# A change to a kernel

A Trainium2 kernel in raw Bass. Each change is traced through the code before it is run; then its result is given, and at the end why.

## The inputs

From the reference program:

~~~python
kernel_name = 'mk_vit_tower_d2_tok_img256_r4_19ad4b'
~~~

The reference program's inputs, by name, type and shape:

~~~text
x: float32 [2, 64, 64, 64]
L0_tok_conv1_w: float32 [16, 64]
L0_tok_conv1_b: float32 [16]
L0_tok_bn_gamma: float32 [16]
L0_tok_bn_beta: float32 [16]
L0_tok_bn_mean: float32 [16]
L0_tok_bn_var: float32 [16]
L0_tok_conv2_w: float32 [9, 16]
L0_tok_conv2_b: float32 [9]
L0_attn_Wq: float32 [64, 64]
L0_attn_bq: float32 [64]
L0_attn_Wk: float32 [64, 64]
L0_attn_bk: float32 [64]
L0_attn_Wv: float32 [64, 64]
L0_attn_bv: float32 [64]
L0_attn_beta: float32 [2]
L0_ffn_Wr: float32 [64, 8]
L0_ffn_W1s: float32 [64, 256]
L0_ffn_b1s: float32 [256]
L0_ffn_W2s: float32 [256, 64]
L0_ffn_b2s: float32 [64]
L0_ffn_W1p: float32 [8, 64, 256]
L0_ffn_b1p: float32 [8, 256]
L0_ffn_W2p: float32 [8, 256, 64]
L0_ffn_b2p: float32 [8, 64]
L1_attn_Wqkv: float32 [64, 192]
L1_attn_bqkv: float32 [192]
L1_ffn_ln1_w: float32 [64]
L1_ffn_ln2_w: float32 [64]
L1_ffn_wq: float32 [64, 64]
L1_ffn_wk: float32 [32, 64]
L1_ffn_wv: float32 [32, 64]
L1_ffn_wo: float32 [64, 64]
L1_ffn_router_w: float32 [8, 64]
L1_ffn_w1: float32 [8, 170, 64]
L1_ffn_w2: float32 [8, 64, 170]
L1_ffn_w3: float32 [8, 170, 64]
~~~

## The kernel

This version passes the check below. Parts that the changes do not touch are left out, as marked.

~~~python
from contextlib import ExitStack
import numpy as np
import concourse.bass as bass
from concourse import mybir
ALU = mybir.AluOpType
ACT = mybir.ActivationFunctionType
F32 = mybir.dt.float32
BF16 = mybir.dt.bfloat16
AX = mybir.AxisListType
P = 128
B = 2
C = 64
S = 64
N = C * S
NT = N // P
T = B * NT
QB = 512
NQ = N // QB
SUB = QB // P
# ... lines 20 to 24 left out
NH, NKV, HD = 4, 2, 16
# ... lines 26 to 33 left out
    def sem(name):
        taken.append(nc.alloc_semaphore(prefix + name))
        return taken[-1]
    return sem
def involution_stage(nc, t, H):
# ... lines 39 to 41 left out
    with ExitStack() as ctx:
        sb = lambda n, s, d=F32: ctx.enter_context(nc.sbuf_tensor(n, s, d))
        ps = lambda n, s, d=F32: ctx.enter_context(nc.psum_tensor(n, s, d))
        sem = stage_semaphores(nc, ctx, "")
# ... lines 46 to 67 left out
        with nc.Block() as block:
            @block.sync
            def _(sp):
# ... lines 71 to 75 left out
                for im in range(B):
                    for i in (1, 0, 2):
                        if im == 0:
                            sp.wait_ge(zeroed[i], 1)
                        for half_p in range(2):
                            lo, hi = max(0, 1 - i), min(S, S + 1 - i)
                            src = t["x_rows"][half_p * S + lo + i - 1:half_p * S + hi + i - 1, im]
                            sp.dma_start(rows[i][half_p * S + lo:half_p * S + hi, im, :, 1:S + 1],
                                         src).then_inc(rows_in[im], 16)
# ... lines 85 to 168 left out
def norm_stage(nc, name, H, XT, ident, centred, eps, gain=None, U=None, parts=None):
    turns = U is None
    G = 16
    NG = T // G
    with ExitStack() as ctx:
        sb = lambda n, s, d=F32: ctx.enter_context(nc.sbuf_tensor(name + n, s, d))
        sem = stage_semaphores(nc, ctx, name)
# ... lines 176 to 178 left out
        tr_ps = [ctx.enter_context(nc.psum_tensor(f"{name}tr_ps{i}", [C, G // 4, QB], F32)) for i in range(2)]
# ... lines 180 to 184 left out
        tokens = lambda g: slice(g * G * P, (g + 1) * G * P)
        with nc.Block() as block:
            @block.vector
            def _(dve):
                n = 0
                for g in range(NG + 2 if parts else NG + 1):
                    k = g % 2
                    if g < NG:
# ... lines 193 to 205 left out
                    if 0 < g <= NG:
# ... lines 207 to 220 left out
                        src = xc[:, k, :, :] if centred else H[:, (g - 1) * G:g * G, :]
                        dst = xc[:, k, :, :] if U is None else U[:, (g - 1) * G:g * G, :]
                        dve.tensor_tensor(dst, src,
# ... lines 224 to 239 left out
            def _(act):
                def copy_out(g):
                    act.wait_ge(transposed, g + 1)
                    out = parts[1][0:C, tokens(g)] if parts else XT[:, tokens(g)]
                    src = tr_ps[g % 2][:, :, :].rearrange("c a q -> c (a q)")
                    if gain is None:
                        act.activation(out, src, ACT.Copy).then_inc(xt_ready, 1)
                    else:
                        act.activation(out, src, ACT.Copy, scale=gain).then_inc(xt_ready, 1)
                    if parts:
                        act.wait_ge(rest_ready, g + 1)
                        act.activation(parts[0][0:C, tokens(g)], rest[:, :], ACT.Copy).then_inc(mid_ready, 1)
                for g in range(NG + 1):
                    if g < NG:
# ... lines 254 to 257 left out
                        src = xc[:, g % 2, :, :] if centred else H[:, g * G:(g + 1) * G, :]
                        act.activation(sq[:, g % 2, :, :], src, ACT.Square).then_inc(sq_ready, 1)
# ... lines 260 to 264 left out
            def _(pe):
                for g in range(NG if turns else 0):
# ... lines 267 to 273 left out
            if parts:
                @block.gpsimd
                def _(pool):
                    for g in range(NG):
                        pool.wait_ge(xt_ready, g + 1)
                        pool.tensor_copy(parts[0][C:2 * C, tokens(g)], parts[1][0:C, tokens(g)]).then_inc(copied, 1)
M_ROW = 96
class AttentionShape:
    def __init__(self, causal, heads):
        self.causal, self.heads = causal, heads
        self.rows = heads * SUB
# ... lines 285 to 287 left out
        self.pv_units = NKV if causal else 1
# ... lines 289 to 297 left out
    def _max_tiles(self, q):
        out = []
        for h in range(self.heads):
# ... lines 301 to 305 left out
    def _units(self, q):
        if not self.causal:
            return [(((0, 2 * u), (0, 2 * u + 1)), 0, False) for u in range(NT // 2)]
        return [(((2 * g, k), (2 * g + 1, k)), max(0, k - SUB * q) * P, k >= SUB * q)
                for k in range(SUB * (q + 1)) for g in range(NKV)]
# ... lines 311 to 314 left out
    def _schedule(self):
# ... lines 316 to 322 left out
        while f < NQ * SUB:
# ... lines 324 to 383 left out
            else:
                steps.append(("f",) + divmod(f, SUB))
                t += (C + 1) * self.heads * 4 * col
# ... lines 387 to 390 left out
def attention_core(nc, ctx, name, sh, H, ident, identb, QT, KT, max_operands, V, mask, fin_rhs, ones):
    sb = lambda n, s, d=F32: ctx.enter_context(nc.sbuf_tensor(name + n, s, d))
    ps = lambda n, s, d=F32: ctx.enter_context(nc.psum_tensor(name + n, s, d))
    sem = stage_semaphores(nc, ctx, name + "core_")
    dt = QT.dtype
    heads, rows, halves, mr = sh.heads, sh.rows, sh.halves, sh.m_rows
    turn = ident if dt == F32 else identb
    per = rows // halves
    NP, PU = sh.probs_bufs, sh.pv_units
    k_exp = M_ROW + mr
    exp_ps = [ps(f"exp_ps{i}", [P, 2, QB]) for i in range(2)]
    max_ps = [ps(f"max_ps{i}", [P, QB]) for i in range(2)]
# ... lines 403 to 409 left out
    total = sb("total", [P, 2, 2, QB]) if heads == 1 else None
    rec = sb("rec", [P, heads])
    scaled = sb("scaled", [P, 2, heads, C]) if heads > 1 else None
# ... lines 413 to 421 left out
    turned = fin_ps[0:mr, :] if dt == F32 else fin_ps[0:mr, :].bitcast(BF16)
    def tensor(pe, im):
        turned_before = read_before = 0
        for step, j, i in sh.steps:
            q = sh.order[j]
            if step == "m":
                h, s, c, keys, diagonal = sh.max_tiles[j][i]
                n = sh.max_first[j] + i
                q0 = q * QB + s * P
                if n >= 2:
                    pe.wait_ge(max_read, im * sh.max_all + n - 1)
                for a, (qs, ks, k_rows) in enumerate(max_operands):
                    mm = pe.matmul(max_ps[n % 2][:, 0:keys], qs[0:k_rows, h, q0:q0 + P],
                                   ks[0:k_rows, sh.kv(h), c * QB:c * QB + keys], start=(a == 0),
                                   stop=a == len(max_operands) - 1 and not diagonal)
                if diagonal:
                    mm = pe.matmul(max_ps[n % 2][:, keys - P:keys], identb[:, :], mask[:, 0, :],
                                   start=False, stop=True)
                mm.then_inc(max_mm, 1)
            elif step == "u":
# ... lines 442 to 447 left out
                for a, (h, k) in enumerate(pair):
                    mm = pe.matmul(exp_ps[n % 2][:, a, c0:QB], KT[0:k_exp, sh.kv(h), k * P:(k + 1) * P],
                                   QT[0:k_exp, h, q * QB + c0:(q + 1) * QB], start=True, stop=not diagonal)
                    if diagonal:
                        mm = pe.matmul(exp_ps[n % 2][:, a, c0:c0 + P], identb[:, :], mask[:, 1, :],
                                       start=False, stop=True)
                mm.then_inc(exp_mm, 1)
            elif step == "p":
# ... lines 456 to 458 left out
                for u in range(i * PU, (i + 1) * PU):
                    pair, c0, _ = sh.units[j][u]
                    n = sh.unit_first[j] + u
                    for a, (h, k) in enumerate(pair):
                        row = sh.sum_rows * (h if sh.causal else a)
                        mm = pe.matmul(o_ps[row:row + sh.sum_rows, c0:QB], V[:, k, sh.kv(h), :],
# ... lines 465 to 467 left out
            elif step == "n":
# ... lines 469 to 473 left out
                for k in range(per):
                    mm = pe.transpose(turned[:, k * P:(k + 1) * P], nm_p[:, i * per + k, :], turn[:, :])
                mm.then_inc(nm_turned, 1)
                turned_before += 1
            elif step == "f":
# ... lines 479 to 485 left out
                if heads == 1:
# ... lines 487 to 493 left out
    def scalar(act, im):
        for step, j, i in sh.steps:
            if step == "u":
# ... lines 497 to 499 left out
                if n >= NP:
                    act.wait_ge(pv_mm, im * sh.pv_all + (n - NP) // PU + 1)
                    if heads == 1:
                        block_no, unit = divmod(n - NP, unit_steps + 1)
                        act.wait_ge(total_step, im * total_all + block_no * unit_steps + max(unit, 1))
                act.activation(probs[:, n % NP, :, c0:QB], exp_ps[n % 2][:, :, c0:QB],
                               ACT.Exp).then_inc(exp_done, 1)
            elif step == "o":
# ... lines 508 to 510 left out
                act.activation(sums[:, :], o_ps[:, :], ACT.Copy).then_inc(o_copied, 1)
    def vector(dve, im):
# ... lines 513 to 518 left out
        for step, j, i in sh.steps:
            q = sh.order[j]
            if step == "m":
# ... lines 522 to 524 left out
                dve.tensor_reduce(mx[:, h * SUB + s, c:c + 1], max_ps[n % 2][:, 0:keys], AX.X,
                                  ALU.max).then_inc(max_read, 1)
            elif step == "c":
                dve.wait_ge(max_read, im * sh.max_all + sh.max_first[j + 1])
                tiles = mx[:, :, 0:sh.chunks(q)]
                if mr == 1:
                    dve.tensor_reduce(nm_p[:, :, 0], tiles, AX.X, ALU.max, negate=True).then_inc(nm_ready, 1)
                    dve.wait_ge(nm_ready, im * NQ + j + 1)
                else:
                    own_step(dve.tensor_reduce(nm[:, 0, :], tiles, AX.X, ALU.max, negate=True))
# ... lines 535 to 539 left out
            elif step == "n":
                dve.wait_ge(nm_turned, im * n_all + j * halves + i + 1)
                hs = slice(i * heads // halves, (i + 1) * heads // halves)
                dve.tensor_copy(QT[M_ROW:M_ROW + mr, hs, q * QB:(q + 1) * QB],
                                turned[:, 0:per * P].rearrange("m (h t) -> m h t", t=QB)
                                ).then_inc(nm_rows, 1)
            elif step == "f":
                n = j * SUB + i
                dve.wait_ge(fin_mm, im * f_all + n + 1)
                fin = fin_ps[:, 0:heads * (C + 1)].rearrange("p (h c) -> p h c", h=heads)
                own_step(dve.reciprocal(rec[:, :], fin[:, :, C]))
                if heads == 1:
# ... lines 552 to 554 left out
                else:
                    dve.wait_ge(head_step, (im * f_all + n + 1) * 3)
                    dve.tensor_tensor(scaled[:, n % 2, :, :], fin[:, :, 0:C],
                                      rec[:, :].unsqueeze(2).broadcast_to([P, heads, C]),
# ... lines 559 to 589 left out
    return tensor, scalar, vector, sum_of_units if heads == 1 else heads_onto_h, head_step, exp_ps, max_ps
def attention0_stage(nc, t, H, XT, ident, identb):
    sh = AttentionShape(causal=False, heads=1)
    with ExitStack() as ctx:
        sb = lambda n, s, d=F32: ctx.enter_context(nc.sbuf_tensor("at0_" + n, s, d))
        sem = stage_semaphores(nc, ctx, "at0_")
        QT, KT = sb("QT", [P, 1, N]), sb("KT", [P, 1, N])
        V = sb("V", [P, NT, 1, C])
# ... lines 598 to 602 left out
        xb = sb("x_image", [C, N])
# ... lines 604 to 607 left out
        tensor, scalar, vector, sum_of_units, _, exp_ps, max_ps = attention_core(
            nc, ctx, "at0_", sh, H, ident, identb, QT, KT,
            [(QM[0], KM[0], P), (QM[1], KM[1], C + 16)], V, None, fin_rhs[:, :], ones[:, :])
        w_in, x_in, zeroed, table_in = sem("w_in"), sem("x_in"), sem("zeroed"), sem("table_in")
        qk_mm, k_ready, q_ready, v_mm, v_ready = (sem("qk_mm"), sem("k_ready"), sem("q_ready"),
                                                  sem("v_mm"), sem("v_ready"))
# ... lines 614 to 617 left out
        with nc.Block() as block:
            @block.sync
            def _(sp):
                for im in range(B):
                    if im:
                        sp.wait_ge(v_mm, im * VG)
                    sp.dma_start(xb[:, :], XT[:, im * N:(im + 1) * N]).then_inc(x_in, 16)
                    if im == 0:
                        sp.dma_start(w[:, :], t["at0_w"]).then_inc(w_in, 16)
                        for half in (0, C):
                            sp.dma_start(bias[half:half + C, :], t["at0_b"]).then_inc(w_in, 16)
                            sp.dma_start(fin_rhs[half:half + C, :], t["ident"][0:C, 0:C]).then_inc(w_in, 16)
                        sp.dma_start(beta[C:C + 4, :], t["at0_beta"]).then_inc(w_in, 16)
                        sp.dma_start(bv[:, :], t["at0_bv"].broadcast_to([P, C])).then_inc(w_in, 16)
                        sp.wait_ge(zeroed, 2)
                        sp.dma_start(QT[C:C + 4, 0, :], t["at0_table"]).then_inc(table_in, 16)
                        sp.dma_start(KT[C:C + 4, 0, :], t["at0_table"]).then_inc(table_in, 16)
# ... lines 635 to 637 left out
                        for dst, src in ((rows(q_rows, 1), rows(q_rows, 0)), (rows(q_rows, 2), table_low[0][C:C + 4, :]),
# ... lines 639 to 641 left out
                            sp.dma_start(dst, src).then_inc(table_done, 16)
            @block.gpsimd
            def _(pool):
                pool.memset(QT[C:M_ROW, 0, :], 0.0).then_inc(zeroed, 1)
                pool.wait_ge(zeroed, 1)
                pool.memset(KT[C:M_ROW, 0, :], 0.0).then_inc(zeroed, 1)
                pool.wait_ge(zeroed, 2)
                pool.memset(KT[M_ROW:M_ROW + 1, 0, :], 1.0).then_inc(zeroed, 1)
# ... lines 650 to 654 left out
            def _(pe):
                pe.wait_ge(w_in, 16 * 7)
                pe.wait_ge(zeroed, 4)
                pe.wait_ge(beta_ready, 1)
                pe.wait_ge(table_done, 16 * 6)
                with pe.Fori(0, B) as im:
                    pe.wait_ge(x_in, im * 16 + 16)
                    for c in range(NQ):
                        if c >= 2:
                            pe.wait_ge(k_high, im * NQ + c - 1)
                            pe.wait_ge(q_ready, im * NQ + c - 1)
                        x = xb[:, c * QB:(c + 1) * QB]
                        pe.matmul(exp_ps[c % 2][:, 0, :], w[:, 0:2 * C], x, start=True,
                                  stop=True).then_inc(qk_mm, 1)
                    for g in range(VG):
                        if g >= 2:
                            pe.wait_ge(v_ready, im * VG + g - 1)
                        for k in range(8):
                            j = g * 8 + k
                            mm = pe.matmul(max_ps[g % 2][:, k * C:(k + 1) * C], xb[:, j * P:(j + 1) * P],
                                           w[:, 2 * C:3 * C], start=True, stop=True)
                        mm.then_inc(v_mm, 1)
                    pe.wait_ge(k_ready, im * NQ + NQ)
                    pe.wait_ge(q_ready, im * NQ + NQ)
                    pe.wait_ge(k_high, im * NQ + NQ)
                    pe.wait_ge(q_copy, im * NQ + NQ)
                    pe.wait_ge(q_split, im * NQ + NQ)
                    pe.wait_ge(k_split, im * 2 * NQ + 2 * NQ)
                    pe.wait_ge(v_ready, im * VG + VG)
                    tensor(pe, im)
            @block.scalar
            def _(act):
                act.wait_ge(w_in, 16 * 7)
                with act.Fori(0, B) as im:
                    for c in range(NQ):
                        act.wait_ge(q_ready, im * NQ + c + 1)
                        cols = slice(c * QB, (c + 1) * QB)
                        keys = exp_ps[c % 2][C:2 * C, 0, :]
                        act.activation(KT[0:C, 0, cols], keys, ACT.Identity, bias=bias[C:2 * C, 1:2]).then_inc(k_ready, 1)
                        act.activation(KM[0][C:2 * C, 0, cols], keys, ACT.Identity,
                                       bias=bias[C:2 * C, 1:2]).then_inc(k_high, 1)
                        act.activation(QM[0][0:C, 0, cols], QT[0:C, 0, cols], ACT.Copy).then_inc(q_high, 1)
                        act.activation(QM[1][0:C, 0, cols], QT[0:C, 0, cols], ACT.Copy).then_inc(q_copy, 1)
                    scalar(act, im)
            def split(dve, im, c):
                cols = slice(c * QB, (c + 1) * QB)
                dve.wait_ge(k_ready, im * NQ + c + 1)
                dve.tensor_copy(KM[0][0:C, 0, cols], KT[0:C, 0, cols]).then_inc(k_split, 1)
                dve.wait_ge(q_high, im * NQ + c + 1)
                dve.tensor_tensor(QM[0][C:2 * C, 0, cols], QT[0:C, 0, cols], QM[0][0:C, 0, cols],
                                  ALU.subtract).then_inc(q_split, 1)
                dve.wait_ge(k_split, im * 2 * NQ + 2 * c + 1)
                dve.tensor_tensor(KM[1][0:C, 0, cols], KT[0:C, 0, cols], KM[0][0:C, 0, cols],
                                  ALU.subtract).then_inc(k_split, 1)
            @block.vector
            def _(dve):
                dve.wait_ge(table_in, 32)
                dve.wait_ge(w_in, 16 * 7)
                dve.tensor_scalar(QT[C:C + 4, 0, :], QT[C:C + 4, 0, :], beta[C:C + 4, 0:1], None,
                                  ALU.mult).then_inc(beta_ready, 1)
                dve.wait_ge(beta_ready, 1)
                for i, (high, whole) in enumerate(((QM[1], QT), (KM[1], KT))):
                    dve.tensor_copy(high[C:C + 4, 0, :], whole[C:C + 4, 0, :]).then_inc(table_high, 1)
                    dve.wait_ge(table_high, 2 * i + 1)
                    dve.tensor_tensor(table_low[i][C:C + 4, :], whole[C:C + 4, 0, :], high[C:C + 4, 0, :],
                                      ALU.subtract).then_inc(table_high, 1)
                with dve.Fori(0, B) as im:
                    for c in range(NQ):
                        cols = slice(c * QB, (c + 1) * QB)
                        dve.wait_ge(qk_mm, im * NQ + c + 1)
                        dve.tensor_scalar(QT[0:C, 0, cols], exp_ps[c % 2][0:C, 0, :],
                                          bias[0:C, 0:1], C ** -0.5, ALU.add, ALU.mult).then_inc(q_ready, 1)
                        if c:
                            split(dve, im, c - 1)
                    split(dve, im, NQ - 1)
                    for g in range(VG):
                        dve.wait_ge(v_mm, im * VG + g + 1)
                        dve.tensor_tensor(V[:, g * 8:(g + 1) * 8, 0, 0:C],
                                          max_ps[g % 2][:, :].rearrange("p (k c) -> p k c", c=C),
                                          bv[:, :].unsqueeze(1).broadcast_to([P, 8, C]),
                                          ALU.add).then_inc(v_ready, 1)
                    vector(dve, im)
# ... lines 737 to 750 stand in the diff
        cos, sin = sb("cos", [P, NT, HD // 2]), sb("sin", [P, NT, HD // 2])
        qk = sb("qk", [P, GT, HQK, HD])
        rot = sb("rot", [P, GT, HQK, HD])
        tmp = sb("tmp", [P, GT, HQK, HD // 2])
        part = sb("parts", [P, 3, GT, HQK, HD], BF16)
        QA, KA = sb("QA", [P, GT, NH, 6, HD], BF16), sb("KA", [P, GT, NKV, 6, HD], BF16)
        tensor, scalar, vector, heads_onto_h, head_step, exp_ps, max_ps = attention_core(
            nc, ctx, "at1_", sh, U, ident, identb, QT, KT, [(QT, KT, M_ROW)], V, mask, wo[:, :], None)
# ... lines 759 to 767 stand in the diff
        def spread(copy, slots, dst, src_heads, done):
            for p, slots_of_part in enumerate(slots):
                for s in slots_of_part:
                    ins = copy(dst[:, :, :, s, :], part[:, p, :, src_heads, :])
            ins.then_inc(done, 1)
        with nc.Block() as block:
# ... lines 774 to 782 stand in the diff
            @block.gpsimd
            def _(pool):
                pool.memset(V[:, :, :, HD:32], 0.0).then_inc(filled, 1)
                pool.wait_ge(filled, 1)
                pool.memset(V[:, :, :, HD:HD + 1], 1.0).then_inc(filled, 1)
                pool.wait_ge(filled, 2)
                pool.memset(KT[M_ROW:M_ROW + sh.m_rows, :, :], 1.0).then_inc(filled, 1)
                pool.wait_ge(filled, 3)
                with pool.Fori(0, B) as im:
                    heads_onto_h(pool, im)
            @block.tensor
            def _(pe):
# ... lines 795 to 864 stand in the diff
                dve.wait_ge(w_in, 16 * len(loads))
                half = HD // 2
                dve.sem_inc(head_step, 6)
                with dve.Fori(0, B) as im:
                    for g in range(NG):
                        dve.wait_ge(qk_ready, im * NG * CG + (g + 1) * CG)
                        tiles = slice(g * GT, (g + 1) * GT)
                        table = lambda x: x[:, tiles, :].unsqueeze(2).broadcast_to([P, GT, HQK, half])
                        lo, hi = qk[:, :, :, 0:half], qk[:, :, :, half:HD]
                        rlo, rhi = rot[:, :, :, 0:half], rot[:, :, :, half:HD]
                        own = 0
                        def step(ins):
                            nonlocal own
                            ins.then_inc(rope, 1)
                            own += 1
                            dve.wait_ge(rope, (im * NG + g) * ROPE_STEPS + own)
                        step(dve.tensor_tensor(rlo, lo, table(cos), ALU.mult))
                        step(dve.tensor_tensor(tmp[:, :, :, :], hi, table(sin), ALU.mult))
                        step(dve.tensor_tensor(rlo, rlo, tmp[:, :, :, :], ALU.subtract))
                        step(dve.tensor_tensor(rhi, hi, table(cos), ALU.mult))
                        step(dve.tensor_tensor(tmp[:, :, :, :], lo, table(sin), ALU.mult))
                        step(dve.tensor_tensor(rhi, rhi, tmp[:, :, :, :], ALU.add))
                        if g:
                            dve.wait_ge(qa_ready, im * NG + g)
                            dve.wait_ge(ka_ready, im * NG + g)
                        r = rot[:, :, :, :]
                        step(dve.tensor_copy(part[:, 0, :, :, :], r))
                        step(dve.tensor_tensor(r, r, part[:, 0, :, :, :], ALU.subtract))
                        step(dve.tensor_copy(part[:, 1, :, :, :], r))
                        step(dve.tensor_tensor(r, r, part[:, 1, :, :, :], ALU.subtract))
# ... lines 895 to 909 stand in the diff
        sem = stage_semaphores(nc, ctx, name)
        most = max(src.shape[1] for src, _ in sets)
        whole = ctx.enter_context(nc.sbuf_tensor(name + "w_whole", [2 * C, len(sets), most], F32))
        rest = ctx.enter_context(nc.sbuf_tensor(name + "w_rest", [2 * C, len(sets), most], F32))
        loaded = [sem(f"w_loaded{n}") for n in range(len(sets))]
        high, left, middle, low = sem("w_high"), sem("w_left"), sem("w_middle"), sem("w_low")
        upper, lower = slice(0, C), slice(C, 2 * C)
        with nc.Block() as block:
            @block.sync
            def _(sp):
                for n, (src, _) in enumerate(sets):
                    for rows in (upper, lower):
                        sp.dma_start(whole[rows, n, 0:src.shape[1]], src).then_inc(loaded[n], 16)
            @block.scalar
            def _(act):
                for n, (src, (hh, mm, lh)) in enumerate(sets):
                    k = src.shape[1]
                    act.wait_ge(loaded[n], 32)
                    act.activation(hh[:, 0:k], whole[:, n, 0:k], ACT.Copy).then_inc(high, 1)
                for n, (src, (hh, mm, lh)) in enumerate(sets):
                    k = src.shape[1]
                    act.wait_ge(left, n + 1)
                    act.activation(mm[:, 0:k], rest[:, n, 0:k], ACT.Copy).then_inc(middle, 1)
                act.wait_ge(middle, len(sets))
            @block.vector
            def _(dve):
                for n, (src, (hh, mm, lh)) in enumerate(sets):
                    k = src.shape[1]
                    dve.wait_ge(high, n + 1)
                    dve.tensor_tensor(rest[:, n, 0:k], whole[:, n, 0:k], hh[:, 0:k],
                                      ALU.subtract).then_inc(left, 1)
                    dve.tensor_copy(lh[lower, 0:k], hh[lower, 0:k]).then_inc(low, 1)
                for n, (src, (hh, mm, lh)) in enumerate(sets):
                    k = src.shape[1]
                    dve.wait_ge(middle, n + 1)
                    dve.tensor_tensor(lh[upper, 0:k], rest[upper, n, 0:k], mm[upper, 0:k],
                                      ALU.subtract).then_inc(low, 1)
                dve.wait_ge(low, 2 * len(sets))
def hidden_plan(experts, size):
    plan, blocks = [], 0
    for k in range(-(-experts * size // P)):
        touched = range(k * P // size, min(experts, -(-(k + 1) * P // size)))
        plan.append([(e, blocks + i, e * size >= k * P, (e + 1) * size <= (k + 1) * P)
                     for i, e in enumerate(touched)])
        blocks += len(touched)
    return plan, blocks
def moe_stage(nc, name, t, H, parts, ident, size, shared, gated, denom_eps):
    E = NE + shared
    NB = T * P // QB
    plan, w2_blocks = hidden_plan(E, size)
    HT = len(plan)
    UP, HB, LAG = (2, 4, 2) if gated else (3, 6, 3)
    last_mix = 4 + shared
    with ExitStack() as ctx:
        sb = lambda n, s, d=F32: ctx.enter_context(nc.sbuf_tensor(name + n, s, d))
        ps = lambda n, s, d=F32: ctx.enter_context(nc.psum_tensor(name + n, s, d))
        sem = stage_semaphores(nc, ctx, name)
        meets = (0, 0, 1)
        wr = [sb(f"router{i}", [P, NE], BF16) for i in range(3)]
        w1 = [sb(f"w1_{i}", [P, HT * P], BF16) for i in range(3)]
        w3 = [sb(f"w3_{i}", [P, HT * P], BF16) for i in range(3)] if gated else None
        w2 = sb("w2", [P, w2_blocks, C])
        b1 = None if gated else sb("b1", [P, HT])
        b2 = None if gated else sb("b2", [E, C])
        rank = sb("rank", [P, NE])
        gate = sb("gate", [P, T, E])
        g = {n: sb("g_" + n, [P, T, NE]) for n in ("p", "eq", "oh", "p2")}
        col = sb("cols", [P, 4, T])
        gate_t = sb("gate_t", [E, T * P]) if shared else None
        gate_b = sb("gate_b", [E, QB]) if shared else None
        shared_out = sb("shared_out", [P, SUB, C]) if shared else None
        act_out = sb("act_out", [P, 2, QB]) if gated else None
        hid = sb("hidden", [P, HB, QB])
        weighted = sb("weighted", [P, SUB, NE, C])
        up = [ps(f"up{i}", [P, 2 if gated else 1, QB]) for i in range(UP)]
        down = [ps(f"down{i}", [P, NE, C]) for i in range(SUB)]
        sh_ps = ps("shared_ps", [P, SUB, C]) if shared else None
        rank_in, w_in, logits_mm = sem("rank_in"), sem("w_in"), sem("logits_mm")
        gate_step, exp_ready = sem("gate_step"), sem("exp_ready")
        gate_turned, gate_out, gate_b_ready = sem("gate_turned"), sem("gate_out"), sem("gate_b_ready")
# ... lines 990 to 997 left out
        TURNS = T // SUB
        with nc.Block() as block:
            @block.sync
            def _(sp):
                sp.dma_start(rank[:, :], t["rank"].broadcast_to([P, NE])).then_inc(rank_in, 16)
                for dst, src in loads:
                    sp.dma_start(dst, t[name + src]).then_inc(w_in, 16)
                if shared:
                    sp.wait_ge(gate_out, TURNS)
# ... lines 1007 to 1010 left out
            def _(pe):
# ... lines 1012 to 1017 left out
                pe.wait_ge(w_in, 16 * len(loads))
                if shared:
                    pe.wait_ge(gate_step, gate_steps)
                    for n in range(TURNS):
# ... lines 1022 to 1027 left out
                    pe.wait_ge(gate_out, TURNS)
                with pe.Fori(0, NB) as nb:
                    def up_products(k):
                        if k >= UP:
                            pe.wait_ge(hid_ready, nb * HT + k - UP + 1)
                        for a, w in enumerate([w1, w3] if gated else [w1]):
# ... lines 1034 to 1038 left out
                    def down_products(tiles):
                        pe.wait_ge(hid_ready, nb * HT + tiles[-1] + 1)
                        if shared and tiles[0] == 0:
                            pe.wait_ge(sh_read, nb + 1)
                            pe.wait_ge(gate_b_ready, nb * 16 + 16)
                        for s in range(SUB):
                            for k in tiles:
# ... lines 1046 to 1057 left out
                            elif tiles[-1] == HT - 1:
                                mm.then_inc(down_done, 1)
                            elif s == SUB - 1:
                                mm.then_inc(down_mm, len(tiles))
# ... lines 1062 to 1075 left out
            def _(act):
                act.wait_ge(gate_step, 2)
                act.activation(g["p"][:, :, :], g["p"][:, :, :], ACT.Exp).then_inc(exp_ready, 1)
                if shared:
                    for n in range(TURNS):
                        act.wait_ge(gate_turned, n + 1)
                        act.activation(gate_t[:, n * QB:(n + 1) * QB], up[n % 2][0:E, 0, :],
                                       ACT.Copy).then_inc(gate_out, 1)
# ... lines 1084 to 1115 left out
            def _(dve):
# ... lines 1117 to 1134 left out
                def first_max(src, largest):
                    step(dve.tensor_reduce(c[largest], src, AX.X, ALU.max))
                    step(dve.tensor_tensor(eq, src, wide(c[largest]), ALU.is_equal))
# ... lines 1138 to 1177 left out
def linear_attention_stage(nc, t, H, XT):
    NBL = 2 * NQ
    with ExitStack() as ctx:
        sb = lambda n, s, d=F32: ctx.enter_context(nc.sbuf_tensor("lin_" + n, s, d))
        ps = lambda n, s, d=F32: ctx.enter_context(nc.psum_tensor("lin_" + n, s, d))
        sem = stage_semaphores(nc, ctx, "lin_")
# ... lines 1184 to 1197 left out
        w_in, proj, q_ready, k_ready, kv_ready, kd_ready, qd_ready = (
            sem(n) for n in ("w_in", "proj", "q_ready", "k_ready", "kv_ready", "kd_ready", "qd_ready"))
# ... lines 1200 to 1205 left out
        with nc.Block() as block:
            @block.sync
            def _(sp):
                for dst, src in loads:
                    sp.dma_start(dst, src).then_inc(w_in, 16)
            @block.tensor
            def _(pe):
                pe.wait_ge(w_in, 16 * len(loads))
                for n in range(NBL + 2):
                    if n < NBL:
# ... lines 1216 to 1219 left out
                        x = XT[:, first(n):first(n) + QB]
# ... lines 1221 to 1255 left out
            def _(act):
                act.wait_ge(w_in, 16 * len(loads))
                for n in range(NBL):
# ... lines 1259 to 1267 left out
                    act.activation(kd[:, n % 2, :, :], kv[:, n % BUFS, :, 0:C], ACT.Copy,
                                   scale=k_decay[:, 0:1]).then_inc(kd_ready, 1)
            @block.vector
            def _(dve):
                dve.memset(state[:, :, 0, :], 0.0).then_inc(zeroed, 1)
                dve.wait_ge(zeroed, 1)
                dve.wait_ge(w_in, 16 * len(loads))
# ... lines 1275 to 1313 left out
def tower(nc, t, out, stages=99, only=None):
    with ExitStack() as ctx:
        sb = lambda n, s, d=F32: ctx.enter_context(nc.sbuf_tensor(n, s, d))
        H = sb("H", [P, T, C])
        ident = sb("ident", [P, P])
        identb = sb("identb", [P, P], BF16)
# ... lines 1320 to 1322 left out
        with nc.Block() as block:
# ... lines 1324 to 1330 left out
            def _(dve):
                dve.wait_ge(in_sem, 16)
                dve.tensor_copy(identb[:, :], ident[:, :]).then_inc(cast_sem, 1)
# ... lines 1334 to 1338 left out
        if run(2):
            with ExitStack() as c2:
                XT = c2.enter_context(nc.sbuf_tensor("XT", [C, T * P], F32))
                norm_stage(nc, "ln1_", H, XT, ident, True, 1e-5)
                attention0_stage(nc, t, H, XT, ident, identb)
        if run(3):
            with ExitStack() as c2:
                XT = [c2.enter_context(nc.sbuf_tensor(f"XT2_{i}", [P, T * P], BF16)) for i in range(2)]
                norm_stage(nc, "ln2_", H, None, ident, True, 1e-5, parts=XT)
                moe_stage(nc, "moe0_", t, H, XT, ident, F0, 1, False, 0.0)
        if run(4):
            with ExitStack() as c2:
                XT = c2.enter_context(nc.sbuf_tensor("XT3", [C, T * P], F32))
                norm_stage(nc, "ln3_", H, XT, ident, True, 1e-5)
                linear_attention_stage(nc, t, H, XT)
        if run(5):
            final_stages(nc, t, H, ident, identb, out)
# ... lines 1356 to 1361 left out
def final_stages(nc, t, H, ident, identb, out):
    flat = lambda x: x[:, :, :].rearrange("p t f -> p (t f)")
    with ExitStack() as ctx:
        U = ctx.enter_context(nc.sbuf_tensor("U", [P, T, C], F32))
        gains = ctx.enter_context(nc.sbuf_tensor("gains", [C, 2], F32))
        gains_in, h_out, h_in, summed, u_out = (
            ctx.enter_context(nc.semaphore(n)) for n in ("gains_in", "h_out", "h_in", "summed", "u_out"))
# ... lines 1369 to 1376 left out
        with ExitStack() as c2:
            XT = c2.enter_context(nc.sbuf_tensor("XT4", [C, T * P], F32))
            norm_stage(nc, "rms1_", U, XT, ident, False, 1e-6, gain=gains[:, 0:1])
            attention1_stage(nc, t, U, XT, ident, identb)
        with ExitStack() as c2:
            XT = [c2.enter_context(nc.sbuf_tensor(f"XT5_{i}", [P, T * P], BF16)) for i in range(2)]
            norm_stage(nc, "rms2_", U, None, ident, False, 1e-6, gain=gains[:, 1:2], parts=XT)
            moe_stage(nc, "moe1_", t, U, XT, ident, F1, 0, True, 1e-9)
# ... lines 1385 to 1405 left out
def rotary_tables():
    inv = 1.0 / 10000.0 ** (np.arange(0, HD, 2, dtype=np.float32) / HD)
    angle = np.outer(np.arange(N, dtype=np.float32), inv).reshape(NT, P, HD // 2).transpose(1, 0, 2)
# ... lines 1409 to 1411 left out
    after = (n[None, :] > n[:, None]) * np.float32(NEG)
    return np.stack([after, after.T], 1).astype(mybir.dt.np(BF16))
def output_rows(wo):
    a = np.zeros((NH, 32, NH, C + 1), np.float32)
    for h in range(NH):
        a[h, :HD, h, :C] = wo[:, h * HD:(h + 1) * HD].T
        a[h, HD, h, C] = 1
    return a.reshape(P, NH * (C + 1))
# ... lines 1420 to 1422 left out
def expert_rows(w2):
    plan, blocks = hidden_plan(*w2.shape[:2])
    a = np.zeros((blocks, P, C), np.float32)
    for k, tile in enumerate(plan):
        for e, n, _, _ in tile:
# ... lines 1428 to 1483 left out
~~~

## The check

Each version is built for the chip and then run in the instruction-level simulator with its race detector on. The run must end, and the outputs must be finite and agree with the reference within bounds. A version can fail by a data race, a semaphore race, a deadlock, NaN or inf, wrong values, a read of memory that it has not written, or a refusal by the build. The simulator fills memory that was never written with NaN and refuses most reads of bytes that still belong to an earlier tile.

## Change 1, to the kernel above

~~~diff
--- before.py
+++ after.py
@@ -737,14 +737,14 @@
 def attention1_stage(nc, t, U, XT, ident, identb):
     sh = AttentionShape(causal=True, heads=NH)
     HQK = NH + NKV
-    GT = 16
+    GT = 8
     NG = NT // GT
     with ExitStack() as ctx:
         sb = lambda n, s, d=F32: ctx.enter_context(nc.sbuf_tensor("at1_" + n, s, d))
         sem = stage_semaphores(nc, ctx, "at1_")
         QT, KT = sb("QT", [P, NH, N], BF16), sb("KT", [P, NKV, N], BF16)
         V = sb("V", [P, NT, NKV, 32])
-        xb = sb("x_image", [C, GT * P])
+        xb = sb("x_image", [C, 2, GT * P])
         w = sb("wqkv", [C, P])
         wo = sb("wo", [P, NH * (C + 1)])
         mask = sb("mask", [P, 2, P], BF16)
@@ -759,9 +759,12 @@
         w_in, x_in, filled = sem("w_in"), sem("x_in"), sem("filled")
         qkv_mm, qk_ready, v_ready, rope = sem("qkv_mm"), sem("qk_ready"), sem("v_ready"), sem("rope")
         parts_ready, qa_ready, ka_ready = sem("parts_ready"), sem("qa_ready"), sem("ka_ready")
-        turned, q_out, k_out = sem("turned"), sem("q_out"), sem("k_out")
+        turned, turned_out = sem("turned"), sem("turned_out")
         CG = GT // SUB
         ROPE_STEPS = 6 + 4
+        TURN = [(QA, QT, slice(0, 2), lambda: exp_ps[0][:, 0, :]), (QA, QT, slice(2, 4), lambda: exp_ps[0][:, 1, :]),
+                (KA, KT, slice(0, 2), lambda: exp_ps[1][:, 0, :])]
+        TURNS = NG * CG * len(TURN)
         loads = [(w[:, :], t["at1_w"]), (wo[:, :], t["at1_wo"]), (cos[:, :, :], t["at1_cos"]),
                  (sin[:, :, :], t["at1_sin"]), (mask[:, :, :], t["causal_mask"])]
         q_slots, k_slots = ((0, 1, 4), (2, 3), (5,)), ((0, 2, 5), (1, 3), (4,))
@@ -774,9 +777,9 @@
             @block.sync
             def _(sp):
                 for n in range(B * NG):
-                    if n:
-                        sp.wait_ge(qkv_mm, n * CG)
-                    sp.dma_start(xb[:, :], XT[:, n * GT * P:(n + 1) * GT * P]).then_inc(x_in, 16)
+                    if n >= 2:
+                        sp.wait_ge(qkv_mm, (n - 1) * CG)
+                    sp.dma_start(xb[:, n % 2, :], XT[:, n * GT * P:(n + 1) * GT * P]).then_inc(x_in, 16)
                     if n == 0:
                         for dst, src in loads:
                             sp.dma_start(dst, src).then_inc(w_in, 16)
@@ -795,70 +798,65 @@
                 pe.wait_ge(w_in, 16 * len(loads))
                 pe.wait_ge(filled, 3)
                 with pe.Fori(0, B) as im:
+                    def project(g):
+                        pe.wait_ge(x_in, (im * NG + g) * 16 + 16)
+                        for c in range(g * CG, (g + 1) * CG):
+                            if c >= 2:
+                                pe.wait_ge(qk_ready, im * NG * CG + (c - 1))
+                                pe.wait_ge(v_ready, im * NG * CG + (c - 1))
+                            for i in range(SUB):
+                                k = (c % CG) * SUB + i
+                                mm = pe.matmul(max_ps[c % 2][:, i * P:(i + 1) * P],
+                                               xb[:, g % 2, k * P:(k + 1) * P], w[:, :], start=True, stop=True)
+                            mm.then_inc(qkv_mm, 1)
+                    project(0)
                     for g in range(NG):
-                        pe.wait_ge(x_in, (im * NG + g) * 16 + 16)
-                        for c in range(CG):
-                            if c >= 2:
-                                n = im * NG * CG + (g * CG + c - 1)
-                                pe.wait_ge(qk_ready, n)
-                                pe.wait_ge(v_ready, n)
-                            for i in range(SUB):
-                                k = c * SUB + i
-                                mm = pe.matmul(max_ps[c % 2][:, i * P:(i + 1) * P], xb[:, k * P:(k + 1) * P],
-                                               w[:, :], start=True, stop=True)
-                            mm.then_inc(qkv_mm, 1)
+                        if g + 1 < NG:
+                            project(g + 1)
                         pe.wait_ge(qa_ready, im * NG + g + 1)
                         pe.wait_ge(ka_ready, im * NG + g + 1)
-                        for c in range(CG):
-                            n = im * NG * CG + (g * CG + c)
-                            if c:
-                                pe.wait_ge(q_out, n)
-                            dst = exp_ps[0][:, :, :].rearrange("p a q -> p (a q)").bitcast(BF16)
-                            for h in range(NH):
-                                for i in range(SUB):
-                                    mm = pe.transpose(dst[0:M_ROW, (h * SUB + i) * P:(h * SUB + i + 1) * P],
-                                                      QA[:, c * SUB + i, h, :, :].rearrange("p s d -> p (s d)"),
-                                                      identb[:, :])
-                            mm.then_inc(turned, 1)
-                            if c:
-                                pe.wait_ge(k_out, n)
-                            dst = exp_ps[1][:, 0, :].bitcast(BF16)
-                            for h in range(NKV):
-                                for i in range(SUB):
-                                    mm = pe.transpose(dst[0:M_ROW, (h * SUB + i) * P:(h * SUB + i + 1) * P],
-                                                      KA[:, c * SUB + i, h, :, :].rearrange("p s d -> p (s d)"),
-                                                      identb[:, :])
-                            mm.then_inc(turned, 1)
-                    pe.wait_ge(q_out, im * NG * CG + NG * CG)
-                    pe.wait_ge(k_out, im * NG * CG + NG * CG)
+                        for c in range(g * CG, (g + 1) * CG):
+                            for part_no, (src, _, heads, bank) in enumerate(TURN):
+                                n = c * len(TURN) + part_no
+                                if n >= len(TURN):
+                                    pe.wait_ge(turned_out, im * TURNS + n - len(TURN) + 1)
+                                for h in range(2):
+                                    for i in range(SUB):
+                                        mm = pe.transpose(
+                                            bank().bitcast(BF16)[0:M_ROW, (h * SUB + i) * P:(h * SUB + i + 1) * P],
+                                            src[:, (c % CG) * SUB + i, heads.start + h, :, :]
+                                            .rearrange("p s d -> p (s d)"), identb[:, :])
+                                mm.then_inc(turned, 1)
+                    pe.wait_ge(turned_out, im * TURNS + TURNS)
                     pe.wait_ge(v_ready, im * NG * CG + NG * CG)
                     tensor(pe, im)
             @block.scalar
             def _(act):
                 with act.Fori(0, B) as im:
-                    for g in range(NG):
-                        for c in range(CG):
-                            act.wait_ge(qkv_mm, im * NG * CG + (g * CG + c + 1))
+                    def projected_out(g):
+                        for c in range(g * CG, (g + 1) * CG):
+                            act.wait_ge(qkv_mm, im * NG * CG + (c + 1))
                             src = max_ps[c % 2][:, :].rearrange("p (i h d) -> p i h d", i=SUB, d=HD)
-                            tiles = slice(c * SUB, (c + 1) * SUB)
-                            if c == 0 and g:
-                                act.wait_ge(parts_ready, im * NG + g)
+                            tiles = slice((c % CG) * SUB, (c % CG + 1) * SUB)
                             act.activation(qk[:, tiles, 0:NH, :], src[:, :, 0:NH, :], ACT.Copy, scale=HD ** -0.5)
                             act.activation(qk[:, tiles, NH:HQK, :], src[:, :, NH:HQK, :],
                                            ACT.Copy).then_inc(qk_ready, 1)
-                            act.activation(V[:, g * GT + c * SUB:g * GT + (c + 1) * SUB, :, 0:HD],
+                            act.activation(V[:, c * SUB:(c + 1) * SUB, :, 0:HD],
                                            src[:, :, HQK:HQK + NKV, :], ACT.Copy).then_inc(v_ready, 1)
+                    projected_out(0)
+                    for g in range(NG):
                         act.wait_ge(parts_ready, im * NG + g + 1)
+                        if g + 1 < NG:
+                            projected_out(g + 1)
                         if g:
-                            act.wait_ge(turned, (im * NG + g) * 2 * CG)
+                            act.wait_ge(turned, im * TURNS + g * CG * len(TURN))
                         spread(lambda o, i: act.activation(o, i, ACT.Copy), q_slots, QA, slice(0, NH), qa_ready)
-                        for c in range(CG):
-                            n = im * NG * CG + (g * CG + c)
-                            act.wait_ge(turned, n * 2 + 1)
-                            q0 = (g * CG + c) * QB
-                            act.activation(QT[0:M_ROW, :, q0:q0 + QB],
-                                           exp_ps[0][0:M_ROW, :, :].rearrange("p a q -> p (a q)").bitcast(BF16)
-                                           .rearrange("p (h q) -> p h q", h=NH), ACT.Copy).then_inc(q_out, 1)
+                        for c in range(g * CG, (g + 1) * CG):
+                            for part_no, (_, dst, heads, bank) in enumerate(TURN):
+                                act.wait_ge(turned, im * TURNS + c * len(TURN) + part_no + 1)
+                                act.activation(dst[0:M_ROW, heads, c * QB:(c + 1) * QB],
+                                               bank().bitcast(BF16)[0:M_ROW, :]
+                                               .rearrange("p (h q) -> p h q", h=2), ACT.Copy).then_inc(turned_out, 1)
                     scalar(act, im)
             @block.vector
             def _(dve):
@@ -895,15 +893,8 @@
                         dve.tensor_copy(part[:, 2, :, :, :], r).then_inc(parts_ready, 1)
                         dve.wait_ge(parts_ready, im * NG + g + 1)
                         if g:
-                            dve.wait_ge(turned, (im * NG + g) * 2 * CG)
+                            dve.wait_ge(turned, im * TURNS + g * CG * len(TURN))
                         spread(dve.tensor_copy, k_slots, KA, slice(NH, HQK), ka_ready)
-                        for c in range(CG):
-                            n = im * NG * CG + (g * CG + c)
-                            dve.wait_ge(turned, n * 2 + 2)
-                            q0 = (g * CG + c) * QB
-                            dve.tensor_copy(KT[0:M_ROW, :, q0:q0 + QB],
-                                            exp_ps[1][0:M_ROW, 0, :].bitcast(BF16)
-                                            .rearrange("p (h q) -> p h q", h=NKV)).then_inc(k_out, 1)
                     vector(dve, im)
 def split_weights_stage(nc, name, sets):
     with ExitStack() as ctx:
~~~

### Trace

1. Hunks in order.
 - `GT` 16 to 8: `NG = 32 // 8 = 4`, `CG = 8 // 4 = 2`. `xb` becomes `[C, 2, GT * P]`.
 - Semaphores `q_out`, `k_out` give way to `turned_out`; `TURN` names three PSUM banks, `TURNS = 4 * 2 * 3 = 24`.
 - Sync: loads into `xb[:, n % 2, :]`, first slot wait at `n >= 2`; `x_in` remains one semaphore.
 - Tensor: `project(g)` runs one group ahead; transposes go in three parts per chunk.
 - Scalar: `projected_out` runs one group ahead; it copies both QT and KT out.
 - Vector: the KT copy is removed; the `turned` threshold is rescaled.

2. Space. `xb` was 16·128·4 = 8192 bytes per partition and is now 2·8·128·4 = 8192. `qk`, `rot`, `tmp`, `part`, `QA` and `KA` halve. No growth.

3. Operands. Each part writes 2 heads × 4 tiles × 128 = 1024 bf16, which is 2048 bytes: exactly one bank. `exp_ps[i]` is `[P, 2, QB]` F32, two banks, so `exp_ps[0][:, 0]`, `exp_ps[0][:, 1]` and `exp_ps[1][:, 0]` are three distinct banks. Transposes have input and output both BF16, with unit steps. The reads are ACT from PSUM, writing SBUF rows 0 to 95. `heads.start + h` gives 0,1 then 2,3 for QA and 0,1 for KA. These match `NH = 4` and `NKV = 2`. `TURN` follows QA, KA and `exp_ps`, so every name is bound.

4. Can `max_ps` be overwritten before it is read? Chunk c uses `max_ps[c % 2]`; for c=2 the PE waits `qk_ready` and `v_ready` at 1, for c=7 at 6, plus 8 per image. Chunk c−2 is the (c−1)-th increment of each. The chunk 0 and 1 matmuls of image 1 come after `tensor(pe, 0)`, whose "n" and "f" steps depend on the vector engine's later use of the maxima: "c" waits `max_read` for all tiles through that block. This closes.

5. Does the run-ahead deadlock? At g=0 the PE projects chunks 0 and 1, then chunk 2 waits `qk_ready` 1 and chunk 3 waits 2. `projected_out(0)` supplies both. DVE waits `(g + 1) * CG` = 2 and produces `parts_ready` 1. ACT then does `projected_out(1)`, needing `qkv_mm` 3 and 4, which the PE issues before it waits for `qa_ready`. ACT spreads QA, DVE spreads KA, and transposes start. At g=2 the PE projects chunks 6 and 7 with thresholds 5 and 6, already supplied. At g=3 nothing is projected. No cycle.

6. Can ACT overwrite `qk` while DVE reads it? `projected_out(g + 1)` follows `act.wait_ge(parts_ready, im * NG + g + 1)`. The DVE rope reads of group g are each waited through `rope` before the copy that raises `parts_ready`. Closed. `part` for group g+1 waits `qa_ready` and `ka_ready` at im·4+g+1, so its readers are finished.

7. QA and KA reuse: group 1 waits `turned` at 6, group 3 at 18, each plus 24·im. Chunk count 2 times 3 parts is 6 increments per group. The Trainium skill says matmuls complete in program order, so the threshold covers every transpose of earlier groups. Image 1 starts at 24, after all of image 0. Closed.

8. Bank turnover: part n waits `turned_out` n−2; n=3 waits 1, n=23 waits 21. Part n−3 is the (n−2)-th copy out of the same bank position. ACT alone raises `turned_out`, in queue order. ACT waits `turned` at c·3+part+1, up to 24. Image 1's first three parts are behind `qa_ready`, which ACT raises after the exps of image 0. Before `tensor(pe, im)` the PE waits `im * TURNS + TURNS`, covering both QT and KT. `q_out` and `k_out` have no remaining printed use.

9. `xb` slot reuse: load n waits `qkv_mm` at (n−1)·2. n=2 waits 2 (group 0 finished with slot 0); n=7 waits 12 (groups 0 to 5 finished, slot 1). `im * NG + g` has the parity of g because NG is 4, so `xb[:, g % 2]` names the slot of load n. Slot reuse is right if the group's matmuls start only after its own load.

10. Does `x_in` prove that? SP issues load 0 `.then_inc(x_in, 16)`, five `w_in` loads, and load 1 `.then_inc(x_in, 16)` with no wait, since `if n >= 2` skips n=1. Loads 0 and 1 are both in flight on one semaphore. The PE runs `pe.wait_ge(x_in, 16)` for group 0.
 The Trainium skill states on its DMA page that a DMA's 16 is made of separate engine completions, that completion is not FIFO per issuing engine, and that with two DMAs in flight on one semaphore the earlier threshold can be met by the later one's increments. For example, 10 from load 0 and 6 from load 1 make 16 while part of slot 0 is missing. Its rule is one semaphore per in-flight slot.

11. Does another line order load 1's increments after that wait? `pe.wait_ge(w_in, 80)` and `filled` order neither load against the other. SP has no wait on `x_in`, nor on the PE before n=1. In the old text `if n: sp.wait_ge(qkv_mm, n * CG)` made load 1 follow group 0's matmuls, hence the wait on load 0; that ordering is what the hunk removed. The suspicion stays open.

12. Later trips: n=2 is issued at `qkv_mm` 2, while load 1 may still be in flight and group 1's wait for 32 pending. At n=3, issued at `qkv_mm` 4, load 2 may be in flight while group 2 waits for 48. The same ambiguity repeats for every later group but the last, whose wait is for the total 128. Elsewhere, printed code with several loads in flight together on one semaphore waits for the full sum (`w_in` 16·7, `table_in` 32) or splits it (`loaded[n]`, `rows_in[im]`).

13. Weighing. Space, operands, banks, QA/KA reuse and the handshake all close. The one fault is in the `x_in` waits of step 12, present structurally on every schedule, since nothing orders the next load's increments with the wait for the load before it. The possible stale read of `xb` follows from it and is second. If the detector took loads on one queue as completing in order it would not be seen, but the cited page denies that order. The forecast is a semaphore race on `x_in`.

Verdict before the run: it fails with a semaphore race (chance of passing: 14 in 100).

### Result

The version failed with a semaphore race.

~~~text
SemaphoreRace: SP (I-9599) increments semaphore 106:at1_x_in from 32 to 48 and is not ordered after PE (I-22157)'s wait for it >= 32, which can be met by SP (I-9597) (incremented it to 32) and also by this update: on hardware the wait may pass after either.
~~~

## Why change 1 failed

Another version passed the same check. Against the failing version:

~~~diff
--- before.py
+++ after.py
@@ -756,7 +756,7 @@
         QA, KA = sb("QA", [P, GT, NH, 6, HD], BF16), sb("KA", [P, GT, NKV, 6, HD], BF16)
         tensor, scalar, vector, heads_onto_h, head_step, exp_ps, max_ps = attention_core(
             nc, ctx, "at1_", sh, U, ident, identb, QT, KT, [(QT, KT, M_ROW)], V, mask, wo[:, :], None)
-        w_in, x_in, filled = sem("w_in"), sem("x_in"), sem("filled")
+        w_in, x_in, filled = sem("w_in"), [sem("x_in0"), sem("x_in1")], sem("filled")
         qkv_mm, qk_ready, v_ready, rope = sem("qkv_mm"), sem("qk_ready"), sem("v_ready"), sem("rope")
         parts_ready, qa_ready, ka_ready = sem("parts_ready"), sem("qa_ready"), sem("ka_ready")
         turned, turned_out = sem("turned"), sem("turned_out")
@@ -779,7 +779,7 @@
                 for n in range(B * NG):
                     if n >= 2:
                         sp.wait_ge(qkv_mm, (n - 1) * CG)
-                    sp.dma_start(xb[:, n % 2, :], XT[:, n * GT * P:(n + 1) * GT * P]).then_inc(x_in, 16)
+                    sp.dma_start(xb[:, n % 2, :], XT[:, n * GT * P:(n + 1) * GT * P]).then_inc(x_in[n % 2], 16)
                     if n == 0:
                         for dst, src in loads:
                             sp.dma_start(dst, src).then_inc(w_in, 16)
@@ -799,7 +799,7 @@
                 pe.wait_ge(filled, 3)
                 with pe.Fori(0, B) as im:
                     def project(g):
-                        pe.wait_ge(x_in, (im * NG + g) * 16 + 16)
+                        pe.wait_ge(x_in[g % 2], (im * (NG // 2) + g // 2) * 16 + 16)
                         for c in range(g * CG, (g + 1) * CG):
                             if c >= 2:
                                 pe.wait_ge(qk_ready, im * NG * CG + (c - 1))
~~~

The message names load 2's increment of `x_in` from 32 to 48 against the PE's wait for 32.

In the failing version every load does `.then_inc(x_in, 16)`, and `if n >= 2` with `sp.wait_ge(qkv_mm, (n - 1) * CG)` lets load 2 go at `qkv_mm` 2, once group 0's matmuls are done. `project(1)` waits for `x_in` 32 behind those matmuls in the PE's program order, and nothing orders load 2's increment after that wait or after load 1's increment, which the wait counts. Load 1 (I-9597) or load 2 (I-9599) can therefore supply the count. The deciding rule is stated by the message, and the Trainium skill's DMA page gives its cause: completions are not FIFO per issuing engine, and two DMAs in flight need a semaphore each where a wait counts only the first.

The original kernel waited `n * CG` for its single buffer, so load n followed the matmuls of group n−1, and hence their wait.

The repair gives each slot its own semaphore: `x_in[n % 2]` and `x_in[g % 2]`, threshold `(im * (NG // 2) + g // 2) * 16 + 16`. Load n+2 waits until group n's matmuls are done, so each semaphore has one load in flight and the last threshold is 64, from four loads. That is a cure.

A chip could be harmed: parts of loads 1 and 2 could fill the count while slot 1 is incomplete, and the DMA page measured stale reads of this kind (not run for this kernel).

The trace in hindsight. Steps 10 to 12 decided it. Step 12 states the reported pair exactly: "n=2 is issued at `qkv_mm` 2, while load 1 may still be in flight and group 1's wait for 32 pending". Step 10 put the wait for 16 with load 1 first; the message names the 32 to 48 increment instead, and does not say why the earlier pair was not reported.

Recounted: 8 loads give 128, load 3 goes at `qkv_mm` 4, load 7 at 12. Step 4 leaned on left-out lines of the attention core for image 1's first chunks. The passing version, with only the `x_in` lines changed, supports the closings on banks, QA/KA reuse and the handshake in the simulator.

To carry over. When a single load buffer becomes two, check that the DMA of the next slot cannot increment the semaphore while a wait on the earlier load is still pending; if it can, and its increment is not ordered after the earlier load's increments either, a semaphore for each slot, with a threshold counted per slot, is a cure.
